# A change to a kernel

A Trainium2 kernel in raw Bass. Each change is traced through the code before it is run; then its result is given, and at the end why.

## The inputs

From the reference program:

~~~python
kernel_name = 'mk_seq_preln_d1_jaxref_r8_dd3721'
_drawn_inputs = setup_inputs
def setup_inputs(seed: int=0):
    np.random.seed(seed)
    _w = jnp.asarray
    def _L0_attn_setup():
        import jax, jax.numpy as jnp
        import numpy as np
        B, L, D_IN, D_OUT, H, WIN = (1, 256, 128, 128, 16, 64)
        D_H = D_OUT // H
        key = jax.random.key(seed)
        ks = jax.random.split(key, 5)
        s = 0.02
        return {'x': jax.random.normal(ks[0], (B, L, D_IN), dtype=jnp.float32), 'Wq': jax.random.normal(ks[1], (D_IN, D_OUT), dtype=jnp.float32) * s, 'Wk': jax.random.normal(ks[2], (D_IN, D_OUT), dtype=jnp.float32) * s, 'Wv': jax.random.normal(ks[3], (D_IN, D_OUT), dtype=jnp.float32) * s, 'Wo': jax.random.normal(ks[4], (D_OUT, D_IN), dtype=jnp.float32) * s}
    _L0_attn_in = _L0_attn_setup()
    def _L0_ffn_setup():
        import jax, jax.numpy as jnp
        import numpy as np
        TOP_K = 2
        CAPACITY_FACTOR = 1.0
        key = jax.random.key(seed)
        ks = jax.random.split(key, 4)
        sl, bs, hs, ffn, E = (256, 8, 128, 512, 8)
        x = jax.random.normal(ks[0], (sl, bs, hs), dtype=jnp.float32)
        w_router = jax.random.normal(ks[1], (hs, E), dtype=jnp.float32) * 0.02
        w1 = jax.random.normal(ks[2], (E, hs, ffn), dtype=jnp.float32) * 0.02
        w2 = jax.random.normal(ks[3], (E, ffn, hs), dtype=jnp.float32) * 0.02
        bias = jnp.zeros((1, 1, hs), dtype=jnp.float32)
        return {'x': x, 'w_router': w_router, 'w1': w1, 'w2': w2, 'bias': bias}
    _L0_ffn_in = _L0_ffn_setup()
    _d = {'L0_attn_x': _L0_attn_in['x'], 'L0_attn_Wq': _L0_attn_in['Wq'], 'L0_attn_Wk': _L0_attn_in['Wk'], 'L0_attn_Wv': _L0_attn_in['Wv'], 'L0_attn_Wo': _L0_attn_in['Wo'], 'L0_ffn_w_router': _L0_ffn_in['w_router'], 'L0_ffn_w1': _L0_ffn_in['w1'], 'L0_ffn_w2': _L0_ffn_in['w2'], 'L0_ffn_bias': _L0_ffn_in['bias']}
    _x0 = _d['L0_attn_x']
    _d['L0_attn_x'] = jax.random.normal(jax.random.fold_in(jax.random.key(seed), 1), (8, 1024, 128), dtype=_x0.dtype)
    del _x0
    return _d
def setup_inputs(seed=0):
    import zlib
    import numpy as np
    out = dict(_drawn_inputs(seed))
    spreads = {'L0_ffn_bias': (0.0, 0.1)}
    factors = {'L0_attn_Wq': 8.0,
     'L0_attn_Wk': 8.0,
     'L0_attn_Wv': 8.0,
     'L0_attn_Wo': 7.971,
     'L0_ffn_w_router': 5.303,
     'L0_ffn_w1': 4.756,
     'L0_ffn_w2': 4.689}
    for name, (base, spread) in spreads.items():
        noise = np.random.default_rng([zlib.crc32(name.encode()), seed]).standard_normal(out[name].shape)
        drawn = base * np.exp(spread * noise) if base else spread * noise
        out[name] = jnp.asarray(drawn.astype(out[name].dtype))
    for name, factor in factors.items():
        out[name] = (out[name] * factor).astype(out[name].dtype)
    return out
~~~

## The kernel

This version passes the check below. Parts that the changes do not touch are left out, as marked.

~~~python
import concourse.bass as bass
from concourse import mybir
from contextlib import ExitStack
F32 = mybir.dt.float32
F32R = mybir.dt.float32r
BF16 = mybir.dt.bfloat16
I32 = mybir.dt.int32
U32 = mybir.dt.uint32
ALU = mybir.AluOpType
ACT = mybir.ActivationFunctionType
AX = mybir.AxisListType
BATCH, SEQ, D = 8, 1024, 128
H, DH, WIN = 16, 8, 64
E, TOPK, F = 8, 2, 512
T = BATCH * SEQ
CAP = TOPK * T // E
P = 128
NTILE = T // P
TILES = SEQ // P
PAIRS = TILES // 2
NPAIR = NTILE // 2
BLK = WIN
HP = H // 2
QUADS = 4
HQ = H // QUADS
HALF = P // 2
UNIT = 2 * 512
STRIP = 32
ROW = D + E + 1
SPP = CAP // P
NEG = -1.0e30
EPS = 1e-5
MAGIC = float(0x5F3759DF)
LOWEST = -104.0
FC = F // P
START = 2
CHUNKS = SPP // 4
ADDED = 16 * 4 * CHUNKS // 2
LN_STEPS = 15
ROUTE_STEPS = 2 + 10 + 3 + 6
COUNTS_READ = 2 + 10 + 3 + 2
MASKS = 19
LATE = 25
def moe_block_kernel(nc, x, wq, wk, wv, wo, w_router, w1, w2, bias, out):
    ctx = ExitStack()
    with ctx:
        def sb(name, shape, dt=F32):
            return ctx.enter_context(nc.sbuf_tensor(name, shape, dt))
        def ps(name, shape):
            return ctx.enter_context(nc.psum_tensor(name, shape, F32))
        def sem(name):
            return ctx.enter_context(nc.semaphore(name))
        slots_dram = nc.dram_tensor("slots_dram", (E * CAP, ROW), F32, kind="Internal").ap()
        wq_sb = sb("wq_sb", [P, D])
        wk_sb = sb("wk_sb", [P, D])
        wv_sb = sb("wv_sb", [P, D])
# ... lines 57 to 68 left out
        before = sb("before", [P, P], BF16)
# ... lines 70 to 85 left out
        xnT = sb("xnT", [P, BLK + SEQ])
        kT = sb("kT", [P, 2, BLK + SEQ])
        v_sb = sb("v_sb", [P, PAIRS, 4, HP, STRIP])
# ... lines 89 to 117 left out
        with nc.sbuf_tensor("empty_rows", [P, SPP, ROW], F32) as empty_rows:
# ... lines 119 to 126 left out
        o_ps = ps("o_ps", [P, 512])
        proj_ps = ps("proj_ps", [P, 512])
        tail_ps = ps("tail_ps", [P, 512])
        ATT, LOGITS, COUNTS, MAXIMA = 128, 256, 256, 384
# ... lines 131 to 155 left out
        s_k_sb = sem("s_k_sb")
        s_v = sem("s_v")
        s_v_sb = sem("s_v_sb")
# ... lines 159 to 164 left out
        s_exp = sem("s_exp")
# ... lines 166 to 207 left out
        def _(sp):
# ... lines 209 to 216 left out
            for two in range(2):
                for j in range(HP):
                    at = two * HP + 4 * (j // 2 % 2) + 2 * (j // 4) + j % 2
                    sp.dma_start(wo_sb[at * DH:(at + 1) * DH, :], wo4[two, j]).then_inc(ld_w, 16)
            sp.dma_start(bias_sb[:, :], bias.rearrange("a b d -> (a b) d").to_broadcast([P, D])).then_inc(ld_w, 16)
            sp.dma_start(x_sb[:, 16:NTILE, :], xr[:, 16:NTILE, :]).then_inc(ld_x[1], 16)
# ... lines 223 to 229 left out
            def put_out(n):
                sp.wait_ge(s_xbias, n + 1)
                sp.dma_start(out_tiles[:, bass.ds(2 * n, 2), :],
                             xbias[:, bass.ds(n % 2, 1)].rearrange("p o s d -> p (o s) d")).then_inc(s_out, 16)
            def stage(g):
                sp.wait_ge(s_slot, g + 1)
                sp.dma_start(send_rows[:, :, :], rows_sb[:, :, :]).then_inc(s_send, 16)
            def load_weights(e, r):
                sp.dma_start(w1_sb[:, r:r + 1, :], w1_e[:, bass.ds(e, 1), :]).then_inc(ld_e[r], 16)
                sp.dma_start(w2_sb[:, r:r + 1, :, :], w2_e[:, bass.ds(e, 1)]).then_inc(ld_e[r], 16)
            w1_e = w1.rearrange("e h f -> h e f")
            w2_e = w2.rearrange("e (c p) h -> p e c h", p=P)
            def sequence(b, first=False):
                for p in range(PAIRS):
                    if not (first and p == 0):
                        put_out(b * PAIRS + p - 1)
                if not first:
                    stage(b - 1)
# ... lines 248 to 254 left out
            def load_slots(e, r):
                for c in range(CHUNKS):
                    sp.dma_start(xg[:, r:r + 1, 4 * c:4 * c + 4, :].rearrange("p o j w -> p o (j w)"),
                                 slots_e[:, bass.ds(e, 1), 4 * c * ROW:4 * (c + 1) * ROW]).then_inc(ld_g[r][c], 16)
# ... lines 259 to 273 left out
        def _(pool):
            pool.memset(ident[:, :], 0.0).then_inc(c_pool, 1)
            pool.memset(headmask[:, :], float(DH) ** -0.5).then_inc(c_pool, 1)
            pool.memset(window[:, :, :], 0.0).then_inc(c_pool, 1)
            pool.memset(before[:, :], 1.0).then_inc(c_pool, 1)
# ... lines 279 to 281 left out
            pool.affine_select(out=headmask[:, :], in_=headmask[:, :], compare_op=ALU.is_ge, fill=0.0, base=0,
                               pattern=[[-DH, H]], channel_multiplier=1).then_inc(c_pool, 1)
            pool.wait_ge(c_pool, 6)
            pool.affine_select(out=headmask[:, :], in_=headmask[:, :], compare_op=ALU.is_ge, fill=0.0,
                               base=DH - 1, pattern=[[DH, H]], channel_multiplier=-1).then_inc(c_pool, 1)
            for half in range(2):
                rows = slice(half * BLK, half * BLK + BLK)
                pool.wait_ge(c_pool, 7 + 6 * half)
                for w in range(3):
                    if w == 0:
                        pool.memset(window[rows, w, 0:BLK], NEG).then_inc(c_pool, 1)
                    else:
                        pool.affine_select(out=window[rows, w, 0:BLK], in_=window[rows, w, 0:BLK],
# ... lines 295 to 299 left out
            pool.wait_ge(c_pool, MASKS)
            pool.memset(v_sb[:, :, :, :, 2 * DH:], 1.0).then_inc(c_ones, 1)
            def late_constants():
                pool.affine_select(out=before[:, :], in_=before[:, :], compare_op=ALU.is_gt, fill=0.0, base=0,
# ... lines 304 to 312 left out
                pool.iota(empty_rows[:, :, ROW - 1].bitcast(I32), pattern=[[1, SPP]], base=T,
                          channel_multiplier=SPP).then_inc(c_pool, 1)
            def send_tile(rows, j, k, slots=slot_id):
                pool.indirect_dma_start(
                    out=slots_dram,
                    out_offset=bass.IndirectOffsetOnAxis(ap=slots[:, k, j:j + 1].bitcast(U32), axis=0),
                    in_=rows[:, j, :],
                    in_offset=None, bounds_check=E * CAP - 1, oob_is_err=False).then_inc(s_scat, 16)
            def send(rows, slots):
                for j in range(TILES):
                    for k in range(2):
                        send_tile(rows, j, k, slots)
            def leave(n, early=False):
                pool.wait_ge(s_x2, 2 * n + 2)
                if not early:
                    pool.wait_ge(s_out, 16 * n)
                pool.tensor_tensor(out=xbias[:, bass.ds(n % 2, 1)].rearrange("p o s d -> p (o s) d"),
                                   in0=x_sb[:, bass.ds(2 * n, 2), :],
                                   in1=bias_sb[:, :].unsqueeze(1).to_broadcast([P, 2, D]),
                                   op=ALU.add).then_inc(s_xbias, 1)
# ... lines 333 to 335 left out
            def sends(b, t, half):
                if (t, half) == ((4, 0) if b < BATCH - 1 else (3, 0)):
                    pool.wait_ge(s_send, START + 16 * (b - 1))
                    pool.sem_inc(s_turn_pool, 1)
                for n, turn in enumerate(this + following if b < BATCH - 1 else at_last):
                    if turn == (t, half) and t >= 3:
                        send_tile(send_rows, n // 2, n % 2)
                if b > 2:
                    for n, turn in enumerate(this + following):
                        if turn == (t, half) and t < 3:
                            send_tile(send_rows, n // 2, n % 2)
            def sent(b):
                pool.wait_ge(s_scat, 16 * TOPK * TILES * (b - 1))
                pool.sem_inc(s_sent, 1)
            def slot(b, t, first=False, second=False):
                for half in range(2):
                    pool.wait_ge(s_scoresT, 2 * (b * TILES + t) + half + 1)
                    if t % 2 == 1 and half == 1 and not (first and t == 1):
                        leave(b * PAIRS + (t - 3) // 2, early=first and t < 5)
                    if not (first or second):
                        sends(b, t, half)
                    if (t, half) == (1, 1) and b > 2:
                        sent(b - 1)
                    if (b, t, half) == (BATCH - 1, 7, 1):
                        sent(b)
# ... lines 361 to 401 left out
        def _(act):
            def normed(n):
                b, p = n // PAIRS, n % PAIRS
                if n == 0:
                    act.wait_ge(s_ln_first, 1)
                else:
                    act.wait_ge(s_ln, 1 if b == 0 else max(b, 2))
                if n >= 2:
                    act.wait_ge(s_xnT, n - 1)
                for s in range(2):
                    last = nc.scalar.activation(xn[:, p % 2, s, :], x_sb[:, 2 * n + s, :], ACT.Identity,
                                                bias=ln1[:, b % 2, 0, 2 * p + s:2 * p + s + 1],
                                                scale=ln1[:, b % 2, 1, 2 * p + s:2 * p + s + 1])
                last.then_inc(s_xn, 1)
            def normed_again(b, h):
                act.wait_ge(s_ln, b + 2)
                act.wait_ge(s_send, START + 16 * (b - 1))
                for t in range(4 * h, 4 * h + 4):
                    last = nc.scalar.activation(rows_sb[:, t, 0:D], x_sb[:, (b - 1) * TILES + t, :], ACT.Identity,
                                                bias=ln2[:, t:t + 1], scale=rs_y[:, t:t + 1])
                last.then_inc(s_xn2, 1)
            def normed_T(n, p, bank=proj_ps):
                act.wait_ge(s_xnT, n + 1)
                nc.scalar.copy(xnT[:, BLK + p * 2 * P:BLK + (p + 1) * 2 * P], bank[:, 0:2 * P]).then_inc(s_xnT_sb, 1)
            def queries(n, p, bank=proj_ps):
                act.wait_ge(s_qk, n + 1)
                if n >= 2:
                    act.wait_ge(s_fill, 4 * n - 4)
                for h in range(HQ):
                    nc.scalar.activation(qbd[:, p % 2, :, :, h, :].rearrange("p s b q -> p (s b) q"),
                                         bank[:, 0:2 * P].rearrange("p (c q) -> p c q", q=BLK), ACT.Copy,
                                         scale=quadmask[:, h:h + 1])
            def keys(n, p, bank=proj_ps):
                for gp in range(2):
                    last = nc.scalar.activation(kT[:, gp, BLK + p * 2 * P:BLK + (p + 1) * 2 * P],
                                                bank[:, 2 * P:4 * P], ACT.Copy, scale=evenodd[:, gp:gp + 1])
                last.then_inc(s_k_sb, 1)
            def values(n, p, bank=proj_ps):
                act.wait_ge(s_v, n + 1)
                def put(out_rows, rows, ring, first, count, tile):
                    out_v = v_sb[out_rows, ring, first:first + 2 * count - 1:2, :, 0:2 * DH]
                    in_v = bank[rows, tile * P:(tile + count) * P].rearrange("p (t j c) -> p t j c", t=count, c=2 * DH)
                    return nc.scalar.activation(out_v, in_v, ACT.Copy)
                low, high = slice(0, BLK), slice(BLK, P)
                put(slice(0, P), slice(0, P), p, 1, 2, 0)
                put(high, low, p, 0, 2, 0)
                put(low, high, p, 2, 1, 0)
                put(low, high, (p + 1) % PAIRS, 0, 1, 1).then_inc(s_v_sb, 1)
            def exps(g, gp):
                act.wait_ge(s_scoresT, 2 * g + gp + 1)
                nc.scalar.activation(probsT[:, gp].rearrange("p b k h q -> p (b k h q)"),
                                     sT_ps[:, gp].rearrange("p b c -> p (b c)"), ACT.Exp).then_inc(s_exp, 1)
            def weighted_out(g):
                act.wait_ge(s_pv, 2 * g + 2)
                nc.scalar.copy(u_sb[:, :, :].rearrange("p i q -> p (i q)"), u_ps[:, :]).then_inc(s_u, 1)
            def context_T(g):
                act.wait_ge(s_ctxT, g + 1)
                nc.scalar.copy(ctxT[:, :], tail_ps[:, 0:P]).then_inc(s_ctxT_sb, 1)
            def normed_again_T(b, h):
                act.wait_ge(s_xn2T, 2 * (b - 1) + h + 1)
                nc.scalar.copy(xn2T[:, h, :], o_ps[:, :]).then_inc(s_xn2T_sb, 1)
            def normed_last():
                act.wait_ge(s_ln, BATCH + 2)
                act.wait_ge(s_send, START + 16 * (BATCH - 1))
                for t in range(6):
                    last = nc.scalar.activation(rows_sb[:, t, 0:D], x_sb[:, (BATCH - 1) * TILES + t, :], ACT.Identity,
                                                bias=ln2[:, t:t + 1], scale=rs_y[:, t:t + 1])
                    if t in (3, 5):
                        last.then_inc(s_xn2, 1)
            def normed_last_T(part, tiles, bank):
                act.wait_ge(s_xn2T, 2 * (BATCH - 1) + part + 1)
                cols = slice(tiles[0] % 4 * P, (tiles[-1] % 4 + 1) * P)
                nc.scalar.copy(xn2T[:, tiles[0] // 4, cols], bank[:, cols]).then_inc(s_xn2T_sb, 1)
            def gate_exps(g):
                act.wait_ge(s_shift, g + 1)
                nc.scalar.activation(r_ex[:, :, :], r_sh[:, :, :], ACT.Exp).then_inc(s_rexp, 1)
            def slot(b, t, first=False, last=False):
                g = b * TILES + t
                if t == 5 and not first:
                    normed_again_T(b, 0)
                exps(g, 0)
                if t == 7 and not first:
                    gate_exps(b - 1)
                if not (first and t == 0):
                    weighted_out(g - 1)
                if t % 2 == 0 and (t < 4 or not last):
                    normed_T(b * PAIRS + (t + 4) // 2, (t + 4) // 2 % PAIRS)
                if t % 2 == 1 and (t < 5 or not last):
                    queries(b * PAIRS + (t + 3) // 2, (t + 3) // 2 % PAIRS)
                if t == 4 and not first:
                    normed_again(b, 0)
                if t == 5 and not first:
                    normed_again_T(b, 1)
                exps(g, 1)
                if t % 2 == 1 and (t < 5 or not last):
                    keys(b * PAIRS + (t + 3) // 2, (t + 3) // 2 % PAIRS)
                if t == 4 and not first:
                    normed_again(b, 1)
                if t % 2 == 1 and (t < 7 or not last):
                    values(b * PAIRS + (t + 1) // 2, (t + 1) // 2 % PAIRS)
                if t == 0 or t in (4, 6) and not last:
                    normed(b * PAIRS + (t + 6) // 2)
                if t == 3 and not last:
                    normed(b * PAIRS + 4)
                if not (first and t == 0):
                    context_T(g - 1)
            normed(0)
            normed_T(0, 0)
            act.wait_ge(c_dve, 1)
            queries(0, 0)
            keys(0, 0)
            act.wait_ge(c_dve, 2)
            act.wait_ge(c_ones, 1)
            values(0, 0, o_ps)
            normed(1)
            normed_T(1, 1, u_ps)
            queries(1, 1, u_ps)
            keys(1, 1, u_ps)
            normed(2)
            for t in range(TILES):
                slot(0, t, first=True)
            for b in range(1, BATCH - 1):
                for t in range(TILES):
                    slot(b, t)
            for t in range(TILES):
                slot(BATCH - 1, t, last=True)
            weighted_out(NTILE - 1)
            context_T(NTILE - 1)
            normed_last()
            normed_last_T(0, range(0, 4), proj_ps)
            normed_last_T(1, range(4, 6), o_ps)
            normed_last_T(2, range(6, 8), u_ps)
            gate_exps(BATCH - 1)
            def slots_hi(q, c):
                act.wait_ge(f_xT, q + 1)
                nc.scalar.activation(xT_hl[:, c % 2, 0, :], slotsT_ps, ACT.Copy).then_inc(f_xT_hi, 1)
            def experts(ee, last=False):
                for c in range(2 * CHUNKS):
                    q = ee * 2 * CHUNKS + c
                    for f in range(FC):
                        act.wait_ge(f_h, q * FC + f + 1)
                        nc.scalar.activation(hT[:, c % 2, f, :], hidden_ps[f], ACT.Gelu_apprx_tanh).then_inc(f_gelu, 1)
                    if not (last and c == 2 * CHUNKS - 1):
                        slots_hi(q + 1, c + 1)
# ... lines 546 to 550 left out
        def _(dve):
            class Chain:
                def __init__(self, done, base):
                    self.done, self.base, self.steps = done, base, 0
                def mark(self, instruction):
                    instruction.then_inc(self.done, 1)
                    self.steps += 1
                def wait(self):
                    dve.wait_ge(self.done, self.base + self.steps)
            def tile_stats(at, tile):
                return nc.vector.bn_stats(stats[:, at, :], x_sb[:, bass.ds(tile, 1), :].rearrange("p o d -> p (o d)"))
            def norms(chain, lo, hi, steps):
# ... lines 563 to 590 left out
            def keep_norms(chain, lo, seq):
                chain.wait()
                nc.vector.scalar_tensor_tensor(out=ln1[:, seq % 2, 0, :], in0=mean[:, lo:lo + TILES], scalar=-1.0,
                                               in1=rs_y[:, lo:lo + TILES], op0=ALU.mult, op1=ALU.mult)
                return nc.vector.tensor_copy(ln1[:, seq % 2, 1, :], rs_y[:, lo:lo + TILES])
            def part_max(u):
                dve.wait_ge(s_fill, u + 1)
                nc.vector.tensor_reduce(kmax[:, u % 2, :], sT_ps[:, u % 2].rearrange("p b (c q) -> p (b c) q", q=32),
                                        AX.X, ALU.max, apply_transpose=True).then_inc(s_kmax, 1)
            def shifts(u):
                dve.wait_ge(s_maxT, u + 1)
                nc.vector.tensor_reduce(negmax[:, :], maxima_ps[u % 2][:, MAXIMA:MAXIMA + P].rearrange("p (k q) -> p q k", q=32),
                                        AX.X, ALU.max, negate=True).then_inc(s_negmax, 1)
                dve.wait_ge(s_negmax, u + 1)
                nc.vector.tensor_copy(negmax_hi[:, :], negmax[:, :]).then_inc(d_hi, 1)
                dve.wait_ge(d_hi, u + 1)
                nc.vector.scalar_tensor_tensor(out=negmax_hl[:, :], in0=negmax_hi[:, :], scalar=lowrow[:, 0:1],
                                               in1=negmax[:, :], op0=ALU.mult, op1=ALU.add).then_inc(d_hl, 1)
                dve.wait_ge(d_hl, u + 1)
                nc.vector.tensor_tensor(out=moving[:, u % 2, :, :],
                                        in0=negmax_hl[:, :].unsqueeze(1).to_broadcast([P, 16, 32]),
                                        in1=blocks[:, :, :],
                                        op=ALU.mult).then_inc(s_moving, 1)
            def normalise(g):
                dve.wait_ge(s_uT, g + 1)
                o = o_ps[:, :].rearrange("p (j c) -> p j c", c=STRIP)
                nc.vector.reciprocal(rden[:, :], o[:, :, 2 * DH]).then_inc(d_rden, 1)
                dve.wait_ge(d_rden, g + 1)
                for par in range(2):
# ... lines 620 to 625 left out
            def residual(g):
                dve.wait_ge(s_att, g + 1)
                t = x_sb[:, bass.ds(g, 1), :].rearrange("p o d -> p (o d)")
                nc.vector.tensor_tensor(out=t, in0=tail_ps[:, ATT:ATT + D], in1=t, op=ALU.add).then_inc(s_x2, 1)
            def logits(b):
                dve.wait_ge(s_lg, b)
                nc.vector.tensor_copy(logits_sb[:, :, :].rearrange("p t e -> p (t e)"),
                                      tail_ps[:, LOGITS:LOGITS + TILES * E]).then_inc(s_lg_sb, 1)
# ... lines 634 to 654 left out
            def shift(chain, g, part):
                lg = logits_sb[:, :, :]
                if part == 0:
                    chain.mark(nc.vector.tensor_reduce(r_m[:, :], lg, AX.X, ALU.max))
                elif part == 1:
                    chain.wait()
                    chain.mark(nc.vector.tensor_tensor(out=r_sh[:, :, :], in0=lg,
                                                       in1=r_m[:, :].unsqueeze(2).to_broadcast([P, TILES, E]),
                                                       op=ALU.subtract))
                else:
                    chain.wait()
                    nc.vector.tensor_scalar(r_sh[:, :, :], r_sh[:, :, :], LOWEST, None, ALU.max).then_inc(s_shift, 1)
                    dve.wait_ge(s_shift, g + 1)
# ... lines 668 to 686 left out
            def positions(chain, g, part):
                if part == 0:
                    dve.wait_ge(s_pos, g + 1)
                    pos = (proj_ps if g == BATCH - 2 else tail_ps)[:, COUNTS:COUNTS + (TILES + 1) * E].rearrange("p (t e) -> p t e", e=E)
                    chain.mark(nc.vector.tensor_tensor(out=r_pos[:, :, :], in0=pos[:, 0:TILES, :],
                                                       in1=r_cnt[:, :].unsqueeze(1).to_broadcast([P, TILES, E]),
                                                       op=ALU.add))
                    chain.wait()
                    chain.mark(nc.vector.tensor_tensor(out=r_cnt[:, :], in0=pos[:, TILES, :], in1=r_cnt[:, :],
                                                       op=ALU.add))
                    return
                chain.wait()
                if part == 1:
                    chain.mark(nc.vector.tensor_scalar(r_t[:, :, :], r_pos[:, :, :], float(CAP), float(1 << 20),
                                                       ALU.is_ge, ALU.mult))
                elif part == 2:
                    chain.mark(nc.vector.tensor_tensor(out=r_pos[:, :, :], in0=r_pos[:, :, :], in1=r_t[:, :, :], op=ALU.add))
                elif part == 3:
                    chain.mark(nc.vector.tensor_tensor(out=r_pos[:, :, :], in0=r_pos[:, :, :],
                                                       in1=eslot[:, :].unsqueeze(1).to_broadcast([P, TILES, E]), op=ALU.add))
                elif part == 4:
                    for k in range(2):
                        last = nc.vector.tensor_tensor(out=r_oh[:, k, :, :], in0=r_oh[:, k, :, :], in1=r_pos[:, :, :],
                                                       op=ALU.mult)
                    chain.mark(last)
                else:
                    slots = slot_id if g < BATCH - 1 else slot_last
                    if g < BATCH - 1:
                        dve.wait_ge(s_sent, START + g)
                    for k in range(2):
                        last = nc.vector.tensor_reduce(slots[:, k, :], r_oh[:, k, :, :], AX.X, ALU.max)
                    last.then_inc(s_slot, 1)
# ... lines 719 to 766 left out
            def gap(b, t, half, chain, first):
                g = b * TILES + t
                if half == 0 and not (first and t < 3) or g == NTILE - 1:
                    at = g - 3 + half
                    dve.wait_ge(s_x2, at + 1)
                    done = tile_stats(at % TILES, at)
                    if t == 2 or half == 1:
                        chain.mark(done)
                if first and t < 2:
                    if t == 1 and half == 0:
                        dve.wait_ge(ld_x[1], 16)
                    for i in range(4 * half, 4 * half + 4):
                        done = tile_stats(t * TILES + i, (1 + t) * TILES + i)
                    if t == 1 and half == 1:
                        chain.mark(done)
            def stats_ahead(b, t, first):
                if t < 2 and not first and b + 2 < BATCH:
                    tile_stats(TILES + 6 + t, (b + 2) * TILES + 6 + t)
                elif t >= 2 and b + 3 < BATCH:
                    tile_stats(TILES + t - 2, (b + 3) * TILES + t - 2)
            def small(b, t, half, chain, route, old_route, first=False, last=False):
                ahead = b + 2 < BATCH
                hi = 2 * TILES if ahead else TILES
                steps = {(2, 0): (1, 3), (2, 1): (3, 6), (3, 0): (6, 10), (3, 1): (10, 13), (4, 0): (13, LN_STEPS)}
                if first:
                    steps = {(2, 0): (1, 4), (2, 1): (4, 9), (3, 0): (9, LN_STEPS)}
                if (t, half) in steps:
                    if (t, half) == (2, 1) and not first:
                        dve.wait_ge(s_xn2, 2 * (b - 1))
                    norms(chain, 0, hi, range(*steps[t, half]))
                    if steps[t, half][1] == LN_STEPS:
                        if first:
                            done = keep_norms(chain, 0, 1)
                        if ahead:
                            dve.wait_ge(s_xn, b * PAIRS + PAIRS)
                            done = keep_norms(chain, TILES, b)
                        if not first:
                            chain.wait()
                            done = nc.vector.scalar_tensor_tensor(out=ln2[:, :], in0=mean[:, 0:TILES], scalar=-1.0,
                                                                  in1=rs_y[:, 0:TILES], op0=ALU.mult, op1=ALU.mult)
                        done.then_inc(s_ln, 1)
                if not first:
                    if (t, half) == (6, 1):
                        shift(route, b - 1, 2)
                        for part in ("equal", "ranks"):
                            pick(route, 0, part)
                    if (t, half) == (7, 0):
                        for part in ("first", "mark"):
                            pick(route, 0, part)
                        for part in ("others", "largest"):
                            pick(route, 1, part)
                    if (t, half) == (7, 1):
                        for part in ("equal", "ranks", "first"):
                            pick(route, 1, part)
                        if last:
                            pick(route, 1, "mark")
                            gates(route, b - 1, 0)
                if b > 1:
                    if (t, half) == (0, 0):
                        pick(old_route, 1, "mark")
                        gates(old_route, b - 2, 0)
                    if (t, half) == (0, 1):
                        for part in (1, 2):
                            gates(old_route, b - 2, part)
                    if (t, half) == (1, 0):
                        gates(old_route, b - 2, 3)
                    if (t, half) == (1, 1):
                        for part in (1, 2, 3):
                            positions(old_route, b - 2, part)
                    if (t, half) == (2, 0):
                        positions(old_route, b - 2, 4)
                    if (t, half) == (2, 1):
                        positions(old_route, b - 2, 5)
            def slot(b, t, chain, route, old_route, first=False, last=False):
                g = b * TILES + t
                ahead = t + 1 < TILES or not last
                part_max(2 * g + 1)
                gap(b, t, 0, chain, first)
                small(b, t, 0, chain, route, old_route, first, last)
                stats_ahead(b, t, first)
                if not (first and t < 2):
                    residual(g - 2)
                if not first and t == 6:
                    logits(b)
                    dve.wait_ge(s_lg_sb, b)
                    for part in range(2):
                        shift(route, b - 1, part)
                if b > 1 and t == 1:
                    positions(old_route, b - 2, 0)
                shifts(2 * g + 1)
                if ahead:
                    part_max(2 * g + 2)
                gap(b, t, 1, chain, first)
                small(b, t, 1, chain, route, old_route, first, last)
                if not (first and t == 0):
                    normalise(g - 1)
                if ahead:
                    shifts(2 * g + 2)
            def sequence(b, old_route, first=False, last=False):
                chain = Chain(d_ln, LN_STEPS * (b + 1))
                route = Chain(d_route, ROUTE_STEPS * (b - 1))
                for t in range(TILES):
                    slot(b, t, chain, route, old_route, first, last)
                assert chain.steps == LN_STEPS + (b == BATCH - 1)
                assert old_route is None or old_route.steps == ROUTE_STEPS
                return None if first else route
            old_route = None
            for b in range(BATCH):
# ... lines 875 to 914 left out
            def split_weights(e, r):
                dve.wait_ge(ld_e[r], 16 * (e - r) + 32)
                dve.sem_inc(s_turn_dve, 1)
                nc.vector.tensor_copy(w1_hl[:, r, 0, :], w1_sb[:, r, :]).then_inc(f_w, 1)
                dve.wait_ge(f_w, e + 1)
                nc.vector.tensor_tensor(out=w1_hl[:, r, 1, :], in0=w1_sb[:, r, :], in1=w1_hl[:, r, 0, :],
                                        op=ALU.subtract).then_inc(f_w_hl, 1)
            def slots_lo(q, c):
                dve.wait_ge(f_xT_hi, q + 1)
                nc.vector.tensor_tensor(out=xT_hl[:, c % 2, 1, :], in0=slotsT_ps, in1=xT_hl[:, c % 2, 0, :],
                                        op=ALU.subtract).then_inc(f_xT_lo, 1)
            def gated(ee, q, c):
                r = c // CHUNKS
                dve.wait_ge(f_y, q + 1)
                if c < 2:
                    dve.wait_ge(f_added, START + 2 * ee)
                else:
                    dve.wait_ge(f_add[c % 2], 16 * 4 * (ee * CHUNKS + c // 2))
                gate = xg[:, r, (c % CHUNKS) * 4:(c % CHUNKS) * 4 + 4, bass.ds(D + 2 * ee + r, 1)]
                nc.vector.tensor_tensor(out=y_sb[:, c % 2, :, :],
                                        in0=y_ps[c % 2][:, :].rearrange("p (k d) -> p k d", k=4),
                                        in1=gate.to_broadcast([P, 4, D]), op=ALU.mult).then_inc(f_y_sb, 1)
# ... lines 937 to 958 left out
        def _(pe):
            mm = nc.tensor.matmul
            def normed_T(n, p, bank=proj_ps):
                pe.wait_ge(s_xn, n + 1)
                for s in range(2):
                    last = nc.tensor.transpose(bank[:, s * P:(s + 1) * P], xn[:, p % 2, s, :], ident[:, :])
                last.then_inc(s_xnT, 1)
            def query_key(n, p, bank=proj_ps):
                pe.wait_ge(s_xnT_sb, n + 1)
                pair = xnT[:, BLK + p * 2 * P:BLK + (p + 1) * 2 * P]
                mm(bank[:, 0:2 * P], wq_sb[:, :], pair, start=True, stop=True)
                mm(bank[:, 2 * P:4 * P], wk_sb[:, :], pair, start=True, stop=True).then_inc(s_qk, 1)
            def values(n, p, bank=proj_ps):
                for s in range(2):
                    at = BLK + (2 * p + s) * P
                    last = mm(bank[:, s * P:(s + 1) * P], xnT[:, at:at + P], wv_sb[:, :], start=True, stop=True)
                last.then_inc(s_v, 1)
            def fill(t, gp):
                for b in range(2):
                    half = slice(b * HALF, (b + 1) * HALF)
                    if t == 0:
                        for blk in range(2):
                            mm(sT_ps[:, gp, b, blk * 2 * P:(blk + 1) * 2 * P], window[half, blk, :],
                               onehot[half, :].unsqueeze(1).to_broadcast([HALF, HQ, BLK]),
                               start=(blk == 0), stop=True, skip_group_check=(blk > 0))
                    else:
                        mm(sT_ps[:, gp, b, :], window[half, 1, :],
                           onehot[half, :].unsqueeze(1).to_broadcast([HALF, 2 * HQ, BLK]), start=True, stop=True)
                for blk in range(2):
                    at = (2 * t + blk) * BLK
                    for b in range(2):
                        rows = slice(b * HALF, (b + 1) * HALF)
                        last = mm(sT_ps[:, gp, b, blk * 2 * P:(blk + 1) * 2 * P], kT[rows, gp, at:at + P],
                                  qbd[rows, t // 2 % 2, t % 2, blk, :, :].rearrange("p h q -> p (h q)"),
                                  start=False, stop=True, skip_group_check=True)
                last.then_inc(s_fill, 1)
            def maxima_T(u):
                pe.wait_ge(s_kmax, u + 1)
                for i in range(4):
                    last = mm(maxima_ps[u % 2][STRIP * i:STRIP * (i + 1), MAXIMA:MAXIMA + P], kmax[:, u % 2, :], ident[:, :],
                              start=True, stop=True)
                last.then_inc(s_maxT, 1)
            def shifted(u):
                pe.wait_ge(s_moving, u + 1)
                for b in range(2):
                    rows = slice(b * HALF, (b + 1) * HALF)
                    last = mm(sT_ps[:, u % 2, b, :], ones[rows, :], moving[rows, u % 2, :, :].rearrange("p c q -> p (c q)"),
                              start=False, stop=True, skip_group_check=True)
                last.then_inc(s_scoresT, 1)
            def weighted(t, gp):
                for blk in range(2):
                    for c in range(4):
                        b, p2 = c // 2, c % 2
                        last = mm(u_ps[STRIP * c:STRIP * (c + 1), (2 * blk + gp) * P:(2 * blk + gp + 1) * P],
                                  v_sb[:, t // 2, 2 * (t % 2) + blk, 4 * b + 2 * gp + p2, :],
                                  probsT[:, gp, b, blk, 2 * p2:2 * p2 + 2, :].rearrange("p h q -> p (h q)"),
                                  start=True, stop=True)
                last.then_inc(s_pv, 1)
            def weighted_T(g):
                pe.wait_ge(s_u, g + 1)
                for i in range(4):
                    last = nc.tensor.transpose(o_ps[:, i * P:(i + 1) * P], u_sb[:, i, :], ident[:, :])
                last.then_inc(s_uT, 1)
            def context_T(g):
                pe.wait_ge(s_ctx, g + 1)
                for blk in range(2):
                    last = mm(tail_ps[:, blk * BLK:(blk + 1) * BLK], ctx_sb[:, blk, :, :].rearrange("p h c -> p (h c)"),
                              fold[:, :], start=True, stop=True)
                last.then_inc(s_ctxT, 1)
            def project(g):
                last = mm(tail_ps[:, ATT:ATT + D], ctxT[:, :], wo_sb[:, :], start=True, stop=True)
                last.then_inc(s_att, 1)
            def normed_again_T(b, h):
                pe.wait_ge(s_xn2, 2 * (b - 1) + h + 1)
                for i in range(4):
                    last = nc.tensor.transpose(o_ps[:, i * P:(i + 1) * P], rows_sb[:, 4 * h + i, 0:D],
                                               ident[:, :])
                last.then_inc(s_xn2T, 1)
            def normed_last_T(part, tiles, bank):
                if part < 2:
                    pe.wait_ge(s_xn2, 2 * (BATCH - 1) + part + 1)
                else:
                    pe.wait_ge(s_xn2_last, 1)
                for i in tiles:
                    last = nc.tensor.transpose(bank[:, i % 4 * P:(i % 4 + 1) * P], rows_sb[:, i, 0:D], ident[:, :])
                last.then_inc(s_xn2T, 1)
            def router_last(part, tiles):
                pe.wait_ge(s_xn2T_sb, 2 * (BATCH - 1) + part + 1)
                for i in tiles:
                    last = mm(tail_ps[:, LOGITS + i * E:LOGITS + (i + 1) * E], xn2T[:, i // 4, (i % 4) * P:(i % 4 + 1) * P],
                              wr_sb[:, :], start=True, stop=True)
                return last
            def router(b, tiles):
                pe.wait_ge(s_xn2T_sb, 2 * (b - 1) + 1 + max(tiles) // 4)
                for i in tiles:
                    last = mm(tail_ps[:, LOGITS + i * E:LOGITS + (i + 1) * E], xn2T[:, i // 4, (i % 4) * P:(i % 4 + 1) * P],
                              wr_sb[:, :], start=True, stop=True)
                return last
            def counts(g, bank=tail_ps):
                pe.wait_ge(s_sel, g + 1)
                sel = r_sel[:, :, :].rearrange("p t e -> p (t e)")
                W = (TILES + 1) * E
                mm(bank[:, COUNTS:COUNTS + W], before[:, :], sel, start=True, stop=False)
                for back in range(1, TILES + 1):
                    last = mm(bank[:, COUNTS + back * E:COUNTS + W], ones[:, :], sel[:, 0:W - back * E],
                              start=False, stop=(back == TILES))
                return last
            def slot(b, t, first=False, last=False):
                g = b * TILES + t
                ahead = t + 1 < TILES or not last
                done, left = not (first and t == 0), not (first and t < 2)
                shifted(2 * g)
                if done:
                    pe.wait_ge(s_exp, 2 * g)
                    weighted((t - 1) % TILES, 1)
                if left:
                    pe.wait_ge(s_ctxT_sb, g - 1)
                    if t == 6 and not first:
                        router(b, range(4, 8)).then_inc(s_lg, 1)
                    if t == 1 and b > 1:
                        counts(b - 2).then_inc(s_pos, 1)
                    project(g - 2)
                if t == 5 and not first:
                    pe.wait_ge(s_xn2T_sb, 2 * (b - 1) + 1)
                maxima_T(2 * g + 1)
                if t % 2 == 1 and (t < 5 or not last):
                    query_key(b * PAIRS + (t + 3) // 2, (t + 3) // 2 % PAIRS)
                if t % 2 == 0 and (t < 4 or not last):
                    n = b * PAIRS + (t + 4) // 2
                    pe.wait_ge(s_v_sb, n - 1)
                    pe.wait_ge(s_k_sb, n)
                    normed_T(n, (t + 4) // 2 % PAIRS)
                pe.wait_ge(s_exp, 2 * g + 1)
                if ahead:
                    if t % 2 == 1:
                        pe.wait_ge(s_k_sb, b * PAIRS + (t + 1) // 2 + 1)
                    fill((t + 1) % TILES, 0)
                if t == 5 and not first:
                    pe.wait_ge(s_negmax, 2 * g + 2)
                    normed_again_T(b, 1)
                shifted(2 * g + 1)
                if t % 2 == 0:
                    pe.wait_ge(s_v_sb, b * PAIRS + t // 2 + 1)
                if done:
                    pe.wait_ge(s_u, g)
                weighted(t, 0)
                if done:
                    if left:
                        pe.wait_ge(s_ctx, g - 1)
                    if t == 5 and not first:
                        pe.wait_ge(s_xn2T_sb, 2 * b)
                    weighted_T(g - 1)
                if not ahead:
                    counts(b - 1, proj_ps).then_inc(s_pos, 1)
                if ahead:
                    maxima_T(2 * g + 2)
                if t % 2 == 1 and (t < 7 or not last):
                    n = b * PAIRS + (t + 1) // 2
                    if t < 5 or not last:
                        pe.wait_ge(s_k_sb, n + 2)
                    values(n, (t + 1) // 2 % PAIRS)
                if ahead:
                    pe.wait_ge(s_exp, 2 * g + 2)
                    fill((t + 1) % TILES, 1)
                if done:
                    if ahead:
                        pe.wait_ge(s_negmax, 2 * g + 3)
                    pe.wait_ge(s_ctx, g)
                    if t == 5 and not first:
                        router(b, range(0, 4))
                    context_T(g - 1)
                if t == 4 and not first:
                    normed_again_T(b, 0)
            def fill_zeros(n):
                for i in range(n):
                    mm(u_ps[:, :], zeros[:, 0:P], zeros[:, :], start=True, stop=True)
            pe.wait_ge(c_zeros, 1)
            fill_zeros(18)
            pe.wait_ge(c_pool, 5)
            normed_T(0, 0)
            fill_zeros(2)
            pe.wait_ge(ld_qkv, 16 * 3)
            query_key(0, 0)
            values(0, 0, o_ps)
            fill_zeros(5)
            pe.wait_ge(c_dve, 1)
            pe.wait_ge(c_pool, MASKS)
            pe.wait_ge(s_k_sb, 1)
            fill(0, 0)
            fill(0, 1)
            normed_T(1, 1, u_ps)
            maxima_T(0)
            query_key(1, 1, u_ps)
            pe.wait_ge(ld_w, 16 * 18)
            for t in range(TILES):
                slot(0, t, first=True)
            pe.wait_ge(c_pool, LATE)
            for b in range(1, BATCH):
                for t in range(TILES):
                    slot(b, t, last=(b == BATCH - 1))
            pe.wait_ge(s_exp, 2 * NTILE)
            weighted(TILES - 1, 1)
            pe.wait_ge(s_ctxT_sb, NTILE - 1)
# ... lines 1162 to 1168 left out
            pe.wait_ge(d_route, ROUTE_STEPS * (BATCH - 2) + COUNTS_READ)
            normed_last_T(0, range(0, 4), proj_ps)
            normed_last_T(1, range(4, 6), o_ps)
            pe.wait_ge(s_x2, NTILE)
# ... lines 1173 to 1178 left out
            PARTS = ((0, 0), (0, 1), (1, 0))
            def slots_T(ee, c):
                pe.wait_ge(ld_g[c // CHUNKS][c % CHUNKS], 16 * ee + 16)
                for k in range(4):
                    last = nc.tensor.transpose(slotsT_ps[:, k * P:(k + 1) * P],
                                               xg[:, c // CHUNKS, (c % CHUNKS) * 4 + k, 0:D], ident[:, :])
                last.then_inc(f_xT, 1)
# ... lines 1186 to 1197 left out
            def results(q, c):
                r = c // CHUNKS
                pe.wait_ge(f_gelu, q * FC + FC)
                pe.wait_ge(f_y_sb, q + 1)
                for k in range(4):
                    for f in range(FC):
                        last = mm(y_ps[c % 2][:, k * D:(k + 1) * D], hT[:, c % 2, f, k * P:(k + 1) * P],
                                  w2_sb[:, r, f, :], start=(f == 0), stop=(f == FC - 1))
                last.then_inc(f_y, 1)
# ... lines 1207 to 1220 left out
            pe.wait_ge(s_u, NTILE)
            pe.wait_ge(s_exp, 2 * NTILE)
            pe.wait_ge(s_xn2T_sb, 2 * (BATCH - 1) + 3)
            slots_T(0, 0)
# ... lines 1225 to 1228 left out
_INS = ["L0_attn_x", "L0_attn_Wq", "L0_attn_Wk", "L0_attn_Wv", "L0_attn_Wo", "L0_ffn_w_router",
        "L0_ffn_w1", "L0_ffn_w2", "L0_ffn_bias"]
def kernel(**inputs):
# ... lines 1232 to 1237 left out
    for name in _INS:
        a = _np.ascontiguousarray(inputs[name])
        arrays[f"in_{name}"] = a
        args.append(nc.dram_tensor(f"in_{name}", a.shape, _mybir.dt.from_np(a.dtype), kind="ExternalInput").ap())
    out = nc.dram_tensor("out_0", (T + CAP, D), _mybir.dt.float32, kind="ExternalOutput").ap()
# ... lines 1243 to 1246 left out
~~~

## The check

Each version is built for the chip and then run in the instruction-level simulator with its race detector on. The run must end, and the outputs must be finite and agree with the reference within bounds. A version can fail by a data race, a semaphore race, a deadlock, NaN or inf, wrong values, a read of memory that it has not written, or a refusal by the build. The simulator fills memory that was never written with NaN and refuses most reads of bytes that still belong to an earlier tile.

## Change 1, to the kernel above

~~~diff
--- before.py
+++ after.py
@@ -436,17 +436,16 @@
                     last = nc.scalar.activation(kT[:, gp, BLK + p * 2 * P:BLK + (p + 1) * 2 * P],
                                                 bank[:, 2 * P:4 * P], ACT.Copy, scale=evenodd[:, gp:gp + 1])
                 last.then_inc(s_k_sb, 1)
-            def values(n, p, bank=proj_ps):
-                act.wait_ge(s_v, n + 1)
-                def put(out_rows, rows, ring, first, count, tile):
-                    out_v = v_sb[out_rows, ring, first:first + 2 * count - 1:2, :, 0:2 * DH]
-                    in_v = bank[rows, tile * P:(tile + count) * P].rearrange("p (t j c) -> p t j c", t=count, c=2 * DH)
-                    return nc.scalar.activation(out_v, in_v, ACT.Copy)
+            def values(n, p, tile, bank=proj_ps):
+                act.wait_ge(s_v, 2 * n + tile + 1)
                 low, high = slice(0, BLK), slice(BLK, P)
-                put(slice(0, P), slice(0, P), p, 1, 2, 0)
-                put(high, low, p, 0, 2, 0)
-                put(low, high, p, 2, 1, 0)
-                put(low, high, (p + 1) % PAIRS, 0, 1, 1).then_inc(s_v_sb, 1)
+                ring, after = (p, 2) if tile == 0 else ((p + 1) % PAIRS, 0)
+                for out_rows, rows, at, place in ((slice(0, P), slice(0, P), p, 2 * tile + 1), (high, low, p, 2 * tile),
+                                                  (low, high, ring, after)):
+                    last = nc.scalar.activation(v_sb[out_rows, at, place, :, 0:2 * DH],
+                                                bank[rows, tile * P:(tile + 1) * P].rearrange("p (j c) -> p j c", c=2 * DH),
+                                                ACT.Copy)
+                last.then_inc(s_v_sb, 1)
             def exps(g, gp):
                 act.wait_ge(s_scoresT, 2 * g + gp + 1)
                 nc.scalar.activation(probsT[:, gp].rearrange("p b k h q -> p (b k h q)"),
@@ -484,6 +483,8 @@
                     gate_exps(b - 1)
                 if not (first and t == 0):
                     weighted_out(g - 1)
+                if t % 2 == 0 and not (first and t == 0):
+                    values(b * PAIRS + t // 2, t // 2 % PAIRS, 1)
                 if t % 2 == 0 and (t < 4 or not last):
                     normed_T(b * PAIRS + (t + 4) // 2, (t + 4) // 2 % PAIRS)
                 if t % 2 == 1 and (t < 5 or not last):
@@ -498,7 +499,7 @@
                 if t == 4 and not first:
                     normed_again(b, 1)
                 if t % 2 == 1 and (t < 7 or not last):
-                    values(b * PAIRS + (t + 1) // 2, (t + 1) // 2 % PAIRS)
+                    values(b * PAIRS + (t + 1) // 2, (t + 1) // 2 % PAIRS, 0)
                 if t == 0 or t in (4, 6) and not last:
                     normed(b * PAIRS + (t + 6) // 2)
                 if t == 3 and not last:
@@ -512,7 +513,8 @@
             keys(0, 0)
             act.wait_ge(c_dve, 2)
             act.wait_ge(c_ones, 1)
-            values(0, 0, o_ps)
+            values(0, 0, 0, o_ps)
+            values(0, 0, 1, o_ps)
             normed(1)
             normed_T(1, 1, u_ps)
             queries(1, 1, u_ps)
@@ -842,8 +844,9 @@
                 ahead = t + 1 < TILES or not last
                 part_max(2 * g + 1)
                 gap(b, t, 0, chain, first)
+                stats_ahead(b, t, first)
+                shifts(2 * g + 1)
                 small(b, t, 0, chain, route, old_route, first, last)
-                stats_ahead(b, t, first)
                 if not (first and t < 2):
                     residual(g - 2)
                 if not first and t == 6:
@@ -853,7 +856,6 @@
                         shift(route, b - 1, part)
                 if b > 1 and t == 1:
                     positions(old_route, b - 2, 0)
-                shifts(2 * g + 1)
                 if ahead:
                     part_max(2 * g + 2)
                 gap(b, t, 1, chain, first)
@@ -968,11 +970,10 @@
                 pair = xnT[:, BLK + p * 2 * P:BLK + (p + 1) * 2 * P]
                 mm(bank[:, 0:2 * P], wq_sb[:, :], pair, start=True, stop=True)
                 mm(bank[:, 2 * P:4 * P], wk_sb[:, :], pair, start=True, stop=True).then_inc(s_qk, 1)
-            def values(n, p, bank=proj_ps):
-                for s in range(2):
+            def values(n, p, tiles, bank=proj_ps):
+                for s in tiles:
                     at = BLK + (2 * p + s) * P
-                    last = mm(bank[:, s * P:(s + 1) * P], xnT[:, at:at + P], wv_sb[:, :], start=True, stop=True)
-                last.then_inc(s_v, 1)
+                    mm(bank[:, s * P:(s + 1) * P], xnT[:, at:at + P], wv_sb[:, :], start=True, stop=True).then_inc(s_v, 1)
             def fill(t, gp):
                 for b in range(2):
                     half = slice(b * HALF, (b + 1) * HALF)
@@ -1083,22 +1084,25 @@
                 maxima_T(2 * g + 1)
                 if t % 2 == 1 and (t < 5 or not last):
                     query_key(b * PAIRS + (t + 3) // 2, (t + 3) // 2 % PAIRS)
-                if t % 2 == 0 and (t < 4 or not last):
-                    n = b * PAIRS + (t + 4) // 2
-                    pe.wait_ge(s_v_sb, n - 1)
-                    pe.wait_ge(s_k_sb, n)
-                    normed_T(n, (t + 4) // 2 % PAIRS)
+                if t % 2 == 0 and not (first and t == 0):
+                    n = b * PAIRS + t // 2
+                    pe.wait_ge(s_v_sb, 2 * n + 1)
+                    values(n, t // 2 % PAIRS, (1,))
                 pe.wait_ge(s_exp, 2 * g + 1)
                 if ahead:
                     if t % 2 == 1:
                         pe.wait_ge(s_k_sb, b * PAIRS + (t + 1) // 2 + 1)
                     fill((t + 1) % TILES, 0)
+                if t % 2 == 0 and (t < 4 or not last):
+                    n = b * PAIRS + (t + 4) // 2
+                    pe.wait_ge(s_v_sb, 2 * (n - 1))
+                    pe.wait_ge(s_k_sb, n)
+                    normed_T(n, (t + 4) // 2 % PAIRS)
                 if t == 5 and not first:
                     pe.wait_ge(s_negmax, 2 * g + 2)
                     normed_again_T(b, 1)
                 shifted(2 * g + 1)
-                if t % 2 == 0:
-                    pe.wait_ge(s_v_sb, b * PAIRS + t // 2 + 1)
+                pe.wait_ge(s_v_sb, 2 * (b * PAIRS + t // 2) + t % 2 + 1)
                 if done:
                     pe.wait_ge(s_u, g)
                 weighted(t, 0)
@@ -1112,14 +1116,14 @@
                     counts(b - 1, proj_ps).then_inc(s_pos, 1)
                 if ahead:
                     maxima_T(2 * g + 2)
+                if ahead:
+                    pe.wait_ge(s_exp, 2 * g + 2)
+                    fill((t + 1) % TILES, 1)
                 if t % 2 == 1 and (t < 7 or not last):
                     n = b * PAIRS + (t + 1) // 2
                     if t < 5 or not last:
                         pe.wait_ge(s_k_sb, n + 2)
-                    values(n, (t + 1) // 2 % PAIRS)
-                if ahead:
-                    pe.wait_ge(s_exp, 2 * g + 2)
-                    fill((t + 1) % TILES, 1)
+                    values(n, (t + 1) // 2 % PAIRS, (0,))
                 if done:
                     if ahead:
                         pe.wait_ge(s_negmax, 2 * g + 3)
@@ -1139,7 +1143,7 @@
             fill_zeros(2)
             pe.wait_ge(ld_qkv, 16 * 3)
             query_key(0, 0)
-            values(0, 0, o_ps)
+            values(0, 0, (0, 1), o_ps)
             fill_zeros(5)
             pe.wait_ge(c_dve, 1)
             pe.wait_ge(c_pool, MASKS)
~~~

### Trace

1. Hunks in order.
   - ACT `values`: one tile per call, `v_sb` from `bank`, `s_v` target `2*n + tile + 1`, one `s_v_sb` increment per tile.
   - ACT `slot`: tile 1 at even t, tile 0 at odd t; startup does both from `o_ps`.
   - DVE `slot`: `stats_ahead` and `shifts(2g+1)` move ahead of `small`, `residual`, `logits` and `positions`. Touched: `stats`, `negmax`, `negmax_hi`, `negmax_hl`, `moving`.
   - PE `values`: `s_v` rises per tile. Tile 1 runs at even t in `proj_ps[:, 128:256]`. `normed_T` follows `fill(.., 0)`, and `fill(.., 1)` precedes tile 0.
   - PE waits on `s_v_sb` are rescaled; startup passes `(0, 1)`.

2. Do the split copies still cover the same places? Tile 0 writes (p,1) on all rows, (p,0) high from low, and (p,2) low from high. Tile 1 writes (p,3), (p,2) high, and ((p+1)%4,0) low. The removed four puts wrote exactly places 1 and 3, 0 and 2 high, 2 low, and next 0 low. The operands are still PSUM reads and SBUF writes on ScalarE, which are legal. Coverage is identical.

3. `s_v` counts. Startup gives 2, and ACT waits for 1 and 2. At t=1 PE issues n=1 tile 0, giving 3; ACT waits 3. At t=2 tile 1 gives 4; ACT waits 4. At t=7, b=0, n=4 tile 0 gives 9, and b=1, t=0 gives 10. In the last sequence t=5 gives 63 and t=6 gives 64, and t=7 adds none. The counts agree.

4. Do the consumers wait for enough? `weighted(t, 0)` at even t needs places 0 and 1. Its wait is `2*(b*PAIRS + t//2) + 1`, so tile 0 of that pair is copied, and for every pair but the first, place 0 low came from the preceding pair's tile 1. At odd t the wait is one more, covering places 2 and 3. Ring slot (p+1)%4 was last read three pairs earlier, behind `s_pv` waits. In the last slot the wait is 64, which also finishes every values read of `proj_ps` before `counts(b - 1, proj_ps)`.

5. Can tile 1's matmul meet an ACT read in `proj_ps`? It waits for `s_v_sb >= 2*n + 1`, tile 0's last copy; the preceding `queries` and `keys` reads are earlier on ACT's in-order queue. `normed_T(n)` then waits for `2 * (n - 1)`. With t=2, b=0: n=3 and the target is 4, the increment of pair 1 tile 1. At first t=0: n=2 and the target is 2, met at startup. The bank is guarded.

6. Does PE against ACT form a cycle? Even slot: ACT does `exps(g,0)`, `weighted_out`, values tile 1, then `normed_T`. PE does `maxima_T`, values tile 1, waits `s_exp 2g+1`, fill, `normed_T`. Each ACT wait names a PE step whose own waits precede it. Odd slot: PE fills half 1 after `exps(g,1)`, then waits for `s_k_sb n+2`, which ACT raises before waiting on `s_v`. No cycle appears there.

7. Does moving `shifts(2g+1)` earlier on DVE deadlock? It waits for `s_maxT 2g+2`. PE reaches `maxima_T(2g+1)` after `shifted(2g)`, `s_exp 2g`, `s_ctxT_sb g-1`, and `s_kmax`, raised by the `part_max` just ahead. At t=1, b>1, PE first runs `counts(b-2)`, waiting for `s_sel`. The body of `gates` that raises `s_sel` is partly left out. Were it part 3, at (1,0), there would be a cycle. In the last sequence only part 0 is pulled forward before `counts`, which points to part 0, issued at t=0. This stays a small uncertainty. `router` at t=6 waits on ACT's slot 5 copy and does not involve the moved work.

8. The other move: does `stats_ahead` ahead of `small` change what `norms` reads? Its lines are
   `tile_stats(TILES + 6 + t, (b + 2) * TILES + 6 + t)` for t<2, and
   `tile_stats(TILES + t - 2, (b + 3) * TILES + t - 2)` for t>=2.
   At t=0 and 1 entries 14 and 15 for sequence b+2 complete the upper half of `stats`. At t=2 entry 8 is overwritten with tile 0 of sequence b+3.

9. Who needs entry 8? `small(b, 2, 0)` calls `norms(chain, 0, hi, ...)` with `hi = 2 * TILES` when b+2<8. It starts at step 1, the first step after the statistics mark, and the result goes to `keep_norms(chain, TILES, b)`, the ln1 of sequence b+2. The body of `norms` is left out, but the old order constrains it: `small(b,2,0)`, then the overwrite of entry 8 at t=2. Since that version passes, entry 8's b+2 statistics must be consumed by the steps of (2,0), or they were never consumed correctly. The gap marks only the completed statistics, so no earlier `norms` step exists.

10. Concrete trip, b=0. `gap` with first and t=1 puts tiles 16..23 in entries 8..15. At t=2, `gap` half 0 does nothing; `stats_ahead` then writes entry 8 from tile 24, since 0+3<8. `norms` steps 1..3 follow and read tile 24's mean and variance as tile 16's. At (3,0) `keep_norms(chain, TILES, 0)` stores them in `ln1[:, 0, :, 0]`. ACT `normed(8)` scales and biases tile 16 with another tile's statistics. The same happens at b=1, 2, 3 and 4, damaging tile 0 of sequences 3 to 6.

11. Would this be a race first? The write at t=2 has no increment, and the Trainium skill's Vector engine page warns that a same-engine read after write needs a semaphore. Between them now stands `shifts`, whose `tensor_reduce` raises `s_negmax`, and DVE waits for it. The DVE queue is strict FIFO, so the earlier bn_stats is ordered before `norms`. The read is orderly but of the wrong data, which is finite.

12. Size of the error. Rows are 128 independent normals, so two rows' means differ by roughly 0.12 and deviations by several percent. That perturbs q, k and v of 128 tokens in five sequences, their attention output, and the normalised rows feeding the router, where close top-2 choices may flip and shift slot numbers. This should exceed a bound, though the bound is not printed.

13. Forecast. The `v_sb` split, the semaphore rescaling and the bank use close. The entry 8 overwrite occurs on every schedule, since both operations are on DVE in program order. The possible `s_sel` cycle rests on unseen lines and ranks below it. Finite but wrong values are expected.

Verdict before the run: it gives wrong values (chance of passing: 5 in 100).

### Result

The version failed with a data race.

~~~text
PsumBankConflict: PSUM bank conflict (core 0): Activation READ(o_ps) and the earlier PE WRITE(o_ps) both use PSUM bank 5, partitions 0-31, and nothing orders them: the earlier instruction is PE instruction #26 and engine Activation is only synchronized with PE instructions through #25.
Prior Instruction I-5885 :  PE Matmult out=[dt.float32@o_ps_set+128:[[512, 128], [1, 128]]] in=[dt.float32@wv_sb_set:[[128, 128], [1, 128]], dt.float32@xnT_set+192:[[1088, 128], [1, 128]]] start_tensor_calc=True stop_tensor_calc=True tile_size=(128, 128) tile_position=(0, 0)  update:S[s_v]++1
Current Instruction I-1142 : ACT Activation wait:S[s_v]>=1 out=[dt.float32@v_sb_set+256:[[4096, 128], [32, 8], [1, 16]]] in=[dt.float32@o_ps_set:[[512, 128], [1, 128]], 0, 1, 0] func=ActivationFunctionType.Copy 
~~~

## Why change 1 failed

Another version passed the same check. Against the failing version:

~~~diff
--- before.py
+++ after.py
@@ -513,6 +513,7 @@
             keys(0, 0)
             act.wait_ge(c_dve, 2)
             act.wait_ge(c_ones, 1)
+            act.wait_ge(s_v, 2)
             values(0, 0, 0, o_ps)
             values(0, 0, 1, o_ps)
             normed(1)
@@ -844,9 +845,8 @@
                 ahead = t + 1 < TILES or not last
                 part_max(2 * g + 1)
                 gap(b, t, 0, chain, first)
+                small(b, t, 0, chain, route, old_route, first, last)
                 stats_ahead(b, t, first)
-                shifts(2 * g + 1)
-                small(b, t, 0, chain, route, old_route, first, last)
                 if not (first and t < 2):
                     residual(g - 2)
                 if not first and t == 6:
@@ -856,6 +856,7 @@
                         shift(route, b - 1, part)
                 if b > 1 and t == 1:
                     positions(old_route, b - 2, 0)
+                shifts(2 * g + 1)
                 if ahead:
                     part_max(2 * g + 2)
                 gap(b, t, 1, chain, first)
~~~

At startup PE runs `values(0, 0, (0, 1), o_ps)`: two matmuls into `o_ps`, columns 0-127 and 128-255, each now with `.then_inc(s_v, 1)`. ACT runs `values(0, 0, 0, o_ps)`, whose wait is `2 * n + tile + 1` = 1. The first matmul meets it, so ACT may read `o_ps` while the second, at offset 128, is still writing. The columns are disjoint, but both lie in PSUM bank 5; the message names this pair, with ACT synchronised only through PE #25 and the write at #26.

Before the change, one increment after the last matmul and `act.wait_ge(s_v, n + 1)` put both writes ahead of every read. In `slot` the split is guarded by `pe.wait_ge(s_v_sb, 2 * n + 1)`; startup has nothing like it.

The added `act.wait_ge(s_v, 2)` cures it: both matmuls finish before the first copy. The rule, bank and quadrant rather than address, stands in the Trainium skill's PSUM page and in the message. That page measures such a collision on trn2 as `PSUM_COLLISION` with wrong reads, so a chip would be exposed when the two overlap.

The trace in hindsight. Step 3 stopped short: its counts are right, but "Startup gives 2, and ACT waits for 1 and 2" compared totals and never asked what PE still writes once the value is 1. Step 5 guarded only tile 1 in `proj_ps` and mentioned startup merely as meeting a target; step 13's "bank use close" was therefore false, and its forecast of finite but wrong values missed the race, which stopped the run first. The startup `(0, 1)` call, the per-matmul `.then_inc(s_v, 1)` and ACT's wait of 1 showed an unguarded write in `o_ps`.

The second fault, steps 8 to 12, follows from the printed order: at b=0, t=2, `stats_ahead` puts tile 24 in entry 8 before `norms` with `hi` = 16 handles tile 16. It is likely real, but not run: the run stopped at startup. The passing version restores `small` before `stats_ahead`. It also puts `shifts` back, so step 7's doubt does not apply there. That the values would exceed the bound, step 12, remains unshown.

To carry over. When one increment after several matmuls into a PSUM bank is split into one per matmul, check at every call site, startup included, that the reader freed by an early count cannot overlap a later matmul in the same bank and quadrant, even at other columns.
